# A change to a kernel

A Trainium2 kernel in Tile. Each change is traced through the code before it is run; then its result is given, and at the end why.

## The kernel

This version passes the check below. Parts that the changes do not touch are left out, as marked.

~~~python
import math
from contextlib import ExitStack
from collections import deque
from itertools import zip_longest
import concourse.bass as bass
import concourse.tile as tile
from concourse import mybir
from concourse._compat import with_exitstack
from concourse.masks import make_identity
F32 = mybir.dt.float32
U32 = mybir.dt.uint32
AF = mybir.ActivationFunctionType
ALU = mybir.AluOpType
AX = mybir.AxisListType
PSUM = bass.MemoryType.PSUM
P = 128
D = 256
S = 256
NH = 16
DH = 16
HG, HR = 4, 32
NQ = 120
EPS = 1e-5
NEG = -1.0e30
LOWEST = -3.0e38
PH, PK, PT = 8, 64, 10
PS = 13
HS = PH * PS
NHI, NLO = 128, 32
NE, FF = 8, 1024
R_W, R_FIRST, R_TOKEN, RW = 256, 258, 259, 260
WX = 2 * FF + FF // P + FF // P * D
C_XBQ, C_XBK, C_PBQ, C_ABQ, C_OCR, C_ABK, C_XBV, C_ABV, C_WCQ, C_WC, C_WQ = 0, 4, 8, 12, 16, 20, 24, 26, 28, 30, 32
N_COLV = C_WQ + 2
R_XBO, R_ABO, R_BL, R_BR, R_SC = 0, 256, 512, 768, 776
N_ROWV = R_SC + 3
@with_exitstack
def tile_decoder(ctx: ExitStack, tc: tile.TileContext, a: dict, out: bass.AP, last: int = 6):
    nc = tc.nc
    B = a["x"].shape[0]
    NT = 2 * B
    CAP = B * S
    serial = [0]
    def T(pool, shape, tag, dt=F32, bufs=None):
        serial[0] += 1
        return pool.tile(shape, dt, tag=tag, name=f"{tag}_{serial[0]}", bufs=bufs)
    def pool(stack, name, bufs=1, space=None):
        kw = {} if space is None else {"space": space}
        return stack.enter_context(tc.tile_pool(name=name, bufs=bufs, **kw))
    cst = pool(ctx, "cst")
    xt = []
    for b in range(B):
        t = T(cst, [P, 2, D], f"x{b}")
        nc.sync.dma_start(t, a["x"][b].rearrange("(t p) d -> p t d", p=P))
        xt.append(t)
    ident = T(cst, [P, P], "ident")
    make_identity(nc, ident)
    colv = T(cst, [P, N_COLV], "colv")
    nc.scalar.dma_start(colv, a["colv"])
    rowv = T(cst, [1, N_ROWV - R_BR], "rowv")
    nc.scalar.dma_start(rowv, a["rowv"][:, R_BR:N_ROWV])
    ones = T(cst, [1, P], "ones")
    nc.vector.memset(ones, 1.0)
    eps = T(cst, [P, 1], "eps")
    nc.vector.memset(eps, EPS)
    mv = T(cst, [P, NT, 2], "mv")
    rstd = T(cst, [P, NT], "rstd")
    def col(c, n=1):
        return colv[:, c : c + n]
    def row(c, n):
        return rowv[:, c - R_BR : c - R_BR + n]
    def long_row(pool_, c):
        t = T(pool_, [1, D], "long_row")
        nc.scalar.dma_start(t, a["rowv"][:, c : c + D])
        return t
    def moments(wk, b):
        for t in range(2):
            st = T(wk, [P, 6], "bnst")
            nc.vector.bn_stats(st, xt[b][:, t, :])
            nc.vector.bn_aggr(mv[:, 2 * b + t, :], st)
    def normalized(wk, b, bufs=None):
        xn = T(wk, [P, 2, D], "xn", bufs=bufs)
        for t in range(2):
            i = 2 * b + t
            nc.vector.tensor_scalar(
                xn[:, t, :], xt[b][:, t, :], mv[:, i, 0:1], rstd[:, i : i + 1], ALU.subtract, ALU.mult
            )
        return xn
    def fresh(wk, b, group=4, bufs=None, known=False):
        if b % group == 0:
            ts = range(2 * b, 2 * (b + group))
            if not known:
                for k in range(b, b + group):
                    moments(wk, k)
            std = T(wk, [P, 2 * group], f"std{group}")
            nc.scalar.activation(std, mv[:, ts.start : ts.stop, 1], AF.Sqrt, bias=eps)
            nc.vector.reciprocal(rstd[:, ts.start : ts.stop], std)
        return normalized(wk, b, bufs)
    def transposed(ps, xn, dst):
        pt = T(ps, [P, 2, 2, P], "t1")
        for dc in range(2):
            for t in range(2):
                nc.tensor.transpose(pt[:, dc, t, :], xn[:, t, dc * P : (dc + 1) * P], ident)
        nc.scalar.copy(dst, pt.rearrange("p c t n -> p c (t n)"))
    def project(o, w, c0, n, rhs, stop=True):
        for dc in range(2):
            nc.tensor.matmul(o, lhsT=w[:, dc, c0 : c0 + n], rhs=rhs[:, dc, :], start=dc == 0, stop=stop and dc == 1)
    def project_rows(o, xT, tok, w, c0, n, bias=None):
        nr = o.shape[0]
        if bias is not None:
            nc.tensor.matmul(o, lhsT=ones[:, 0:nr], rhs=bias, start=True, stop=False)
        for dc in range(2):
            nc.tensor.matmul(
                o, lhsT=xT[:, dc, tok], rhs=w[:, dc, c0 : c0 + n], start=bias is None and dc == 0, stop=dc == 1
            )
    def run(stages, n, gap, joint=(2, 3), side=None):
        with tc.manual_schedule(engines={mybir.EngineType.PE}):
            for v in range(n + len(stages) - 1):
                going = {i: stage(v - i) for i, stage in enumerate(stages) if 0 <= v - i < n}
                pairs = [going.pop(i) for i in joint if i in going]
                others = deque(going.values())
                def others_go(k):
                    while k and others:
                        g = others.popleft()
                        if next(g, 0) is None:
                            others.append(g)
                            k -= 1
                others_go(2)
                held = []
                for g in pairs:
                    step = next(g)
                    while step is None:
                        others_go(1)
                        step = next(g)
                    held.append(step)
                while held:
                    others_go(gap(v))
                    for pair in zip_longest(*(mms for mms, _ in held)):
                        for mm in pair:
                            if mm is not None:
                                mm()
                    for _, after in held:
                        after()
                    if side is not None and v >= side[0]:
                        next(side[1], None)
                    held = [step for step in (next(g, None) for g in pairs) if step is not None]
                others_go(-1)
    class Attention:
        abufs = 4
        def __init__(self, pools, prepare, ready, kts, causal=None, band=None, qbias=None, w=None, badd=None, then=None):
            self.wk, self.ps, self.psa, self.psb = pools
            self.prepare_, self.ready_, self.kts, self.causal, self.band = prepare, ready, kts, causal, band
            self.qbias, self.w, self.badd, self.then = qbias, w, badd, then
            self.c = {}
        def stages(self):
            return [self.prepare, self.ready, self.maxima, self.weigh, self.values, self.finish]
        def prepare(self, b):
            c = self.c[b] = {}
            yield from self.prepare_(b, c)
            nc.gpsimd.memset(c["q"][:, :, :, DH : DH + 1], 0.0)
            if self.badd is not None:
                nc.gpsimd.tensor_tensor(xt[b], xt[b], self.badd.unsqueeze(1).to_broadcast([P, 2, D]), ALU.add)
        def ready(self, b):
            c = self.c[b]
            yield from self.ready_(b, c)
            if "kT" not in c:
                c["kT"] = T(self.wk, [P, HG, S], "kT", bufs=3)
                yield from self.turned(c["kT"], c["k"])
            c["qT"] = T(self.wk, [P, HG, S], "qT", bufs=2)
            yield from self.turned(c["qT"], c["q"], self.qbias)
        def turned(self, dst, src, bias=None):
            for gp in range(0, HG, 2):
                pt = T(self.ps, [P, 2, 2, P], "t1")
                for g in range(2):
                    for t in range(2):
                        h = HG * (gp + g)
                        nc.tensor.transpose(
                            pt[:, g, t, :], src[:, t, h : h + HG, :].rearrange("p h r -> p (h r)"), ident
                        )
                pf = pt.rearrange("p g t n -> p g (t n)")
                if bias is None:
                    nc.scalar.copy(dst[:, gp : gp + 2, :], pf)
                else:
                    for g in range(2):
                        nc.scalar.activation(
                            dst[:, gp + g, :], pf[:, g, :], AF.Identity, bias=bias[:, gp + g : gp + g + 1]
                        )
                yield
        def scores(self, sc, lhs, ls, rhs, rs, g0, ng, rp):
            def one(r, g):
                rows_ = slice(HR * (rp + r), HR * (rp + r + 1))
                nc.tensor.matmul(
                    sc[0 : ls.stop - ls.start, r, g, 0 : rs.stop - rs.start],
                    lhsT=lhs[rows_, g0 + g, ls],
                    rhs=rhs[rows_, g0 + g, rs],
                    start=True,
                    stop=True,
                )
            return [lambda r=r, g=g: one(r, g) for g in range(ng) for r in range(2)]
        def maxima(self, b):
            c, wk = self.c[b], self.wk
            qT = c["qT"]
            for qt in range(2):
                qs = slice(qt * P, (qt + 1) * P)
                nk = sum(kn for k0, kn, q0 in self.kts if q0 < (qt + 1) * P)
                ng = 4 if nk <= P else 2
                for g0 in range(0, HG, ng):
                    for rp in (0, 2):
                        sc = T(self.psa, [P, 2, ng, 512 // ng], "sa")
                        mms = self.scores(sc, qT, qs, c["kT"], slice(0, nk), g0, ng, rp)
                        to = c["q"][:, qt, HG * g0 : HG * (g0 + ng), DH].rearrange("p (g r) -> p r g", r=HG)
                        to = to[:, rp : rp + 2, :]
                        def after(sc=sc, to=to, nk=nk, ng=ng):
                            if self.causal is None:
                                nc.vector.tensor_reduce(to, sc[:, :, :, 0:nk], AX.X, ALU.max)
                                return
                            own = T(wk, [P, 2, ng, P], "own", bufs=1)
                            for r in range(2):
                                nc.vector.tensor_tensor(
                                    own[:, r],
                                    sc[:, r, :, nk - P : nk],
                                    self.causal.unsqueeze(1).to_broadcast([P, ng, P]),
                                    ALU.add,
                                )
                            if nk == P:
                                nc.vector.tensor_reduce(to, own, AX.X, ALU.max)
                                return
                            m = T(wk, [P, 2, 2, ng], "m2")
                            nc.vector.tensor_reduce(m[:, 0], sc[:, :, :, 0 : nk - P], AX.X, ALU.max)
                            nc.vector.tensor_reduce(m[:, 1], own, AX.X, ALU.max)
                            nc.vector.tensor_tensor(to, m[:, 0], m[:, 1], ALU.max)
                        yield mms, after
        def weigh(self, b):
            c, wk = self.c[b], self.wk
            qmT = T(wk, [P, HG, S], "qmT")
            yield from self.turned(qmT, c["q"], self.qbias)
            c["pT"] = {}
            per = max(512 // (S - q0) for k0, kn, q0 in self.kts)
            for gp in range(0, HG, per):
                for kt in reversed(range(len(self.kts))):
                    k0, kn, q0 = self.kts[kt]
                    nq = S - q0
                    ng = 512 // nq
                    for g0 in range(gp, gp + per, ng):
                        for rp in (2, 0):
                            sc = T(self.psb, [P, 2, ng, nq], "sb")
                            mms = self.scores(sc, c["kT"], slice(k0, k0 + kn), qmT, slice(q0, S), g0, ng, rp)
                            pT = T(wk, [P, 2, ng, nq], "pT", bufs=self.pbufs)
                            for g in range(ng):
                                c["pT"][kt, g0 + g, rp] = pT, g
                            def after(sc=sc, pT=pT, kt=kt, kn=kn, ng=ng):
                                nc.scalar.activation(pT[0:kn], sc[0:kn], AF.Exp, scale=1.0 / math.sqrt(DH))
                                if self.causal is not None:
                                    own = pT[:, :, :, 0:P]
                                    nc.gpsimd.affine_select(
                                        own, own, pattern=[[0, 2], [0, ng], [1, P]], compare_op=ALU.is_ge, fill=0.0,
                                        base=0, channel_multiplier=-1,
                                    )
                                if self.band is not None:
                                    q1, n = self.band[kt]
                                    for r in range(2):
                                        own = pT[:, r, :, q1 : q1 + n]
                                        nc.gpsimd.tensor_tensor(
                                            own, own, self.bandf[:, kt, 0:n].unsqueeze(1).to_broadcast([P, ng, n]),
                                            ALU.mult,
                                        )
                            yield mms, after
        def values(self, b):
            c, wk, ps = self.c[b], self.wk, self.ps
            oS = T(wk, [P, HG, S], "oS", bufs=1)
            for g0 in range(0, HG, 2):
                oT = T(ps, [P, 2, S], "t2")
                for g in range(2):
                    for qt in range(2):
                        kts = [kt for kt in range(len(self.kts)) if self.kts[kt][2] <= qt * P]
                        for kt in kts:
                            k0, kn, q0 = self.kts[kt]
                            for r in range(HG):
                                pT, i = c["pT"][kt, g0 + g, r // 2 * 2]
                                nc.tensor.matmul(
                                    oT[HR * r : HR * (r + 1), g, qt * P : (qt + 1) * P],
                                    lhsT=c["v"][0:kn, kt, HG * (g0 + g) + r, :],
                                    rhs=pT[0:kn, r % 2, i, qt * P - q0 : (qt + 1) * P - q0],
                                    start=kt == kts[0],
                                    stop=kt == kts[-1],
                                )
                    yield
                nc.scalar.copy(oS[:, g0 : g0 + 2, :], oT)
                yield
            for t in range(2):
                ts = slice(t * P, (t + 1) * P)
                o = T(ps, [P, NH, HR], "t2")
                for g in range(HG):
                    nc.tensor.transpose(
                        o[:, HG * g : HG * (g + 1), :].rearrange("p h r -> p (h r)"), oS[:, g, ts], ident
                    )
                rs = T(wk, [P, NH], "rs")
                nc.vector.reciprocal(rs, o[:, :, DH])
                ao = T(wk, [P, NH, DH], "ao", bufs=self.abufs)
                nc.vector.tensor_tensor(ao, o[:, :, 0:DH], rs.unsqueeze(2).to_broadcast([P, NH, DH]), ALU.mult)
                c["ao", t] = ao
                yield
        def finish(self, b):
            c, wk, ps = self.c[b], self.wk, self.ps
            for t in range(2):
                aof = c["ao", t].rearrange("p h d -> p (h d)")
                pt = T(ps, [P, 2, P], "t2")
                for k in range(2):
                    nc.tensor.transpose(pt[:, k, :], aof[:, k * P : (k + 1) * P], ident)
                aoT = T(wk, [P, 2, P], "aoT")
                nc.scalar.copy(aoT, pt)
                c["aoT", t] = aoT
                yield
            for t in range(2):
                y = T(ps, [P, D], "t2")
                project_rows(y, c["aoT", t], slice(0, P), self.w, 0, D)
                nc.vector.tensor_add(xt[b][:, t, :], xt[b][:, t, :], y)
                yield
            if self.then is not None:
                self.then(b)
            del self.c[b]
    def ringed(pool_, shape, tag, n, value):
        ring = []
        for i in range(n):
            t = T(pool_, shape, f"{tag}{i}")
            nc.gpsimd.memset(t, value)
            ring.append(t)
        return ring
    def folded(st_pool, ps, w, bv, bo):
        bvb = T(st_pool, [P, 2, P], "bvb")
        nc.vector.tensor_copy(bvb, col(bv, 2).unsqueeze(2).to_broadcast([P, 2, P]))
        pb = T(ps, [P, D], "t1")
        for c in range(2):
            nc.tensor.matmul(pb, lhsT=bvb[:, c, :], rhs=w[:, c, :], start=c == 0, stop=False)
        nc.tensor.matmul(pb, lhsT=ones, rhs=long_row(st_pool, bo), start=False, stop=True)
        r = T(st_pool, [P, D], "brow")
        nc.vector.tensor_copy(r, pb)
        return r
    def done():
        for b in range(B):
            nc.sync.dma_start(out[b * S : (b + 1) * S, :].rearrange("(t p) d -> p t d", p=P), xt[b])
    rows = T(pool(ctx, "dr", 1, bass.MemoryType.DRAM), [NE * CAP, RW], "rows")
    EARLY = 3
# ... lines 344 to 350 left out
    shift = T(w0, [P, NT], "shift")
    for u in range(EARLY):
        units[u] = {"unit": u, "xnT": T(w0, [P, 2, P], f"xnT{u}")}
    found = [(T(w0, [P, 2 * PH, 16], f"v{i}"), T(w0, [P, 2 * PH, 16], f"vi{i}", U32)) for i in range(EARLY)]
    def scaling(us):
        nc.scalar.activation(rstd[:, us], mv[:, us, 1], AF.Sqrt, bias=eps)
        nc.vector.reciprocal(rstd[:, us], rstd[:, us])
        nc.vector.scalar_tensor_tensor(shift[:, us], mv[:, us, 0], -1.0, rstd[:, us], ALU.mult, ALU.mult)
    def front(u, res, wk, ps, psb, qtag=("qT",)):
        b, t = divmod(u, 2)
        xn = T(wk, [P, D], "xn", bufs=1)
# ... lines 362 to 369 left out
        yield
        pq = T(*psb(4, P))
        for c in range(4):
            project(pq[:, c, :], wq, c * P, P, xnT)
# ... lines 374 to 376 left out
        yield
        sc = res["sc"] = res.get("sc") or T(wk, [P, 2 * PH, PK], "sc", bufs=2)
        for c in range(0, 4, 2):
            pS = T(*psb(2, 2 * P))
            for k in range(2):
                nc.tensor.matmul(pS[:, k, :], lhsT=qT[:, c + k, :], rhs=keys12, start=True, stop=True)
            nc.scalar.copy(sc[:, 4 * c : 4 * c + 8, :].rearrange("p (c n) k -> p c (n k)", c=2), pS)
            yield
    def lists(res, wk, finer=False):
        sc = res["sc"]
        v, vi = res["v"], res["vi"] = found[res["unit"] % len(found)]
        for g0 in range(0, 2 * PH, 2):
            gs = (g0, g0 + 1)
            scratch = [T(wk, [P, PK], "scratch", bufs=2 if finer else 4) for _ in gs]
            for g in gs:
                nc.vector.max(out=v[:, g, 0:8], in_=sc[:, g, :])
            for g in gs:
                nc.vector.max_index(out=vi[:, g, 0:8], in_max=v[:, g, 0:8], in_values=sc[:, g, :])
            for g in gs:
                nc.vector.match_replace(
                    out=scratch[g - g0], in_to_replace=v[:, g, 0:8], in_values=sc[:, g, :], imm_value=LOWEST
                )
            if finer:
# ... lines 400 to 405 left out
    with ExitStack() as st:
# ... lines 407 to 427 left out
        AHEAD = 8
        items = [(0, b) for b in range(AHEAD)]
        for b in range(B):
            items.append((1, b))
            if b + AHEAD < B:
                items.append((0, b + AHEAD))
        place = {item: n for n, item in enumerate(items)}
        def self_prepare(b, c):
            xnT = T(wk, [P, 2, S], "xnT", bufs=1)
            transposed(ps, fresh(wk, b, bufs=1), xnT)
            yield
            k, q, v = c["k"], c["q"], c["v"] = ks[b % 2], qs[place[0, b] % 4], vs[place[0, b] % 5]
            for t in range(2):
                ts = slice(t * P, (t + 1) * P)
                pp = T(ps, [P, 2 * NH, 2, half], "t1")
                project_rows(pp.rearrange("p h s d -> p (h s d)"), xnT, ts, wa, 0, 2 * D)
                ra = T(wk, [P, 2 * NH, 2, half], "ra", bufs=1)
                rb = T(wk, [P, 2 * NH, 2, half], "rb", bufs=1)
                nc.vector.tensor_tensor(
                    ra.rearrange("p h s d -> p (h s) d"),
                    pp.rearrange("p h s d -> p (h s) d"),
                    rope[:, t, 0:1, :].to_broadcast([P, 4 * NH, half]),
                    ALU.mult,
                )
                for s in range(2):
                    nc.vector.tensor_tensor(
                        rb[:, :, s, :],
                        pp[:, :, 1 - s, :],
                        rope[:, t, 1 + s : 2 + s, :].to_broadcast([P, 2 * NH, half]),
                        ALU.mult,
                    )
                for i, to in enumerate((k, q)):
                    hs = slice(i * NH, (i + 1) * NH)
                    nc.gpsimd.tensor_tensor(
                        to[:, t, :, 0:DH],
                        ra[:, hs].rearrange("p h s d -> p h (s d)"),
                        rb[:, hs].rearrange("p h s d -> p h (s d)"),
                        ALU.add,
                    )
                yield
            pv = T(ps, [P, 2, D], "t1")
            for t in range(2):
                project_rows(pv[:, t, :], xnT, slice(t * P, (t + 1) * P), wa, 2 * D, D)
            nc.scalar.copy(v[:, :, :, 0:DH], pv.rearrange("p t (h d) -> p t h d", h=NH))
            yield
        def nothing(b, c):
            yield from ()
        def cross_prepare(b, c):
            cT = T(wk, [P, 2, NQ], "cT")
            nc.sync.dma_start(cT, a["ctxT"][b].rearrange("(c p) q -> p c q", p=P))
            xnT = T(wk, [P, 2, S], "xnT", bufs=1)
            transposed(ps, fresh(wk, b, 2, bufs=1, known=True), xnT)
            yield
            q, v = c["q"], c["v"] = qs[place[1, b] % 4], vs[place[1, b] % 5]
            pq = T(ps, [P, 2, D], "t1")
            for t in range(2):
                project_rows(pq[:, t, :], xnT, slice(t * P, (t + 1) * P), wx, 0, D)
            nc.scalar.copy(q[:, :, :, 0:DH], pq.rearrange("p t (h d) -> p t h d", h=NH))
            c["cT"] = cT
            yield
        def cross_ready(b, c):
            cT, v = c["cT"], c["v"]
            pk = T(ps, [P, HG, P], "t1")
            c["kT"] = T(wk, [P, HG, S], "kT", bufs=3)
            for g in range(HG):
                project(pk[:, g, 0:NQ], wx, D + g * P, P, cT)
            for g in range(HG):
                nc.scalar.activation(c["kT"][:, g, 0:NQ], pk[:, g, 0:NQ], AF.Identity, bias=col(C_XBK + g))
            yield
            pv = T(ps, [P, D], "t1")
            project_rows(pv[0:NQ], cT, slice(0, NQ), wx, 3 * D, D)
            nc.scalar.copy(v[0:NQ, 0, :, 0:DH], pv[0:NQ].rearrange("p (h d) -> p h d", h=NH))
            yield
        def first_units():
            yield
            for b in range((EARLY + 1) // 2):
                scaling(slice(2 * b, min(2 * b + 2, EARLY)))
            yield
            for u in range(EARLY):
                units[u]["sc"] = T(wk, [P, 2 * PH, PK], "sc", bufs=1)
                yield from front(u, units[u], wk, ps, lambda *shape: (ps, [P, *shape], "t1"), ("pqT", F32, 1))
                yield from lists(units[u], wk, True)
        wxo = wx[:, :, 4 * D : 5 * D]
        layers = [
            Attention(pools, self_prepare, nothing, [(0, P, 0), (P, P, P)], causal=causal, w=wo,
                then=lambda b: moments(wk, b),
            ),
            Attention(
                pools, cross_prepare, cross_ready, [(0, NQ, 0)], qbias=col(C_XBQ, HG), w=wxo,
                badd=folded(w1, ps, wxo, C_XBV, R_XBO), then=lambda b: moments(wk, b),
            ),
        ]
        for layer in layers:
            layer.pbufs, layer.abufs = 9, 3
        def both(i):
            return lambda n: layers[items[n][0]].stages()[i](items[n][1])
        def gap(v):
            return 3 if all(items[n][0] for n in (v - 2, v - 3) if 0 <= n < 2 * B) else 2
        run([both(i) for i in range(6)], 2 * B, gap, side=(place[1, (EARLY - 1) // 2] + 7, first_units()))
    if last == 2:
        return done()
    with ExitStack() as st:
        w3 = pool(st, "w3")
        w_dn = T(w3, [P, 2, NLO, NHI], "w_dn")
        w_up = T(w3, [P, NLO, D], "w_up")
        for dc in range(2):
            nc.sync.dma_start(w_dn[:, dc], a["p_dn"][dc * P : (dc + 1) * P])
        nc.sync.dma_start(w_up, a["p_up"])
        iota = T(w3, [P, PK], "iota")
        nc.gpsimd.iota(iota, pattern=[[1, PK]], base=0, channel_multiplier=0, allow_small_or_imprecise_dtypes=True)
        wk = pool(st, "wk3", 1)
        ps = pool(st, "ps3", 2, PSUM)
        ps2 = pool(st, "acc3", 1, PSUM)
        psb = pool(st, "big3", 1, PSUM)
        ps3 = pool(st, "wij3", 2, PSUM)
        NC = 16
        L = 4
        STEPS = NLO // L
        NA, NB = 2 * PT, (PT - 2) * 3
        def big(*shape):
            return psb, [P, *shape], "big"
        def choice(res):
            v, vi = res["v"], res["vi"]
            ix = T(wk, [P, 2 * PH, PT], "ix")
            nc.scalar.copy(ix, vi[:, :, 0:PT])
            v4 = v.rearrange("p (h s) k -> p h s k", s=2)
            ix4 = ix.rearrange("p (h s) k -> p h s k", s=2)
            def halves(u):
                return (
                    u[:, :, 0:NA].rearrange("p h (i j) -> p h i j", j=PT),
                    u[:, :, NA : NA + NB].rearrange("p h (i j) -> p h i j", j=3),
                )
            parts = ((0, 2, PT), (2, PT, 3))
            sums = T(wk, [P, PH, NA + NB], "sums")
            for o, (i0, i1, nj) in zip(halves(sums), parts):
                nc.vector.tensor_tensor(
                    o,
                    v4[:, :, 0, i0:i1].unsqueeze(3).to_broadcast([P, PH, i1 - i0, nj]),
                    v4[:, :, 1, 0:nj].unsqueeze(2).to_broadcast([P, PH, i1 - i0, nj]),
                    ALU.add,
                )
            bv = T(wk, [P, PH, 16], "bv")
            left = T(wk, [P, PH, NA + NB], "left")
            for hs in (range(0, 2), range(2, 5), range(5, PH)):
                for h in hs:
                    nc.vector.max(out=bv[:, h, 0:8], in_=sums[:, h, :])
                for h in hs:
                    nc.vector.match_replace(
                        out=left[:, h, :], in_to_replace=bv[:, h, 0:8], in_values=sums[:, h, :], imm_value=LOWEST
                    )
                for h in hs:
                    nc.vector.max(out=bv[:, h, 8:16], in_=left[:, h, :])
                if hs[-1] < PH - 1:
                    yield
            nc.vector.memset(bv[:, :, PT:16], LOWEST)
            ex = T(wk, [P, PH, NA + NB], "ex")
            nc.gpsimd.tensor_tensor(ex, sums, bv[:, :, 0:1].to_broadcast([P, PH, NA + NB]), ALU.subtract)
            nc.scalar.activation(ex, ex, AF.Exp)
            yield
            rest = T(wk, [P, PH, NA + NB], "rest")
            for h in range(PH):
                nc.vector.match_replace(
                    out=rest[:, h, :], in_to_replace=bv[:, h, 8:16], in_values=left[:, h, :], imm_value=LOWEST
                )
            on = rest
            nc.vector.tensor_scalar(on, rest, LOWEST, None, ALU.is_equal)
            yield
            X = T(wk, [P, 3, PH, NA + NB], "X")
            nc.vector.tensor_tensor(X[:, 0], on, ex, ALU.mult)
            for k in range(2):
                for o, m, (i0, i1, nj) in zip(halves(X[:, 1 + k]), halves(on), parts):
                    w = ix4[:, :, 0, i0:i1].unsqueeze(3) if k == 0 else ix4[:, :, 1, 0:nj].unsqueeze(2)
                    nc.vector.tensor_tensor(o, m, w.to_broadcast([P, PH, i1 - i0, nj]), ALU.mult)
            yield
            Xf = X.rearrange("p k h c -> p (k h) c")
            slots = T(wk, [P, 3, PH, PS], "slots", bufs=2)
            Sf = slots.rearrange("p k h s -> p (k h) s")
            def at(i, j):
                return i * PT + j if i < 2 else NA + (i - 2) * 3 + j
            def cells(i, j, n=1):
                return Xf[:, :, at(i, j) : at(i, j) + n]
            nc.scalar.copy(Sf[:, :, 0:1], cells(0, 0))
            nc.gpsimd.tensor_tensor(
                Sf[:, :, 1:9], cells(0, 1, 8), Xf[:, :, at(2, 0) : at(9, 0) + 1 : 3][:, :, ::-1], ALU.add
# ... lines 612 to 626 left out
        def turned(slots):
            wij = T(ps3, [HS, 3, P], "wij")
            for i in range(3):
                nc.tensor.transpose(wij[:, i, :], slots[:, i].rearrange("p h s -> p (h s)"), ident)
            w = T(wk, [HS, P], "w", bufs=2)
            nc.scalar.copy(w, wij[:, 0, :])
            return wij, w
        def places(turned, c):
# ... lines 635 to 637 left out
            for k in (1, 2):
# ... lines 639 to 644 left out
                )
                hot.append(t)
            nc.gpsimd.tensor_tensor(
                hot[1], hot[1], w[:, cs].unsqueeze(2).to_broadcast([HS, NC, PK]), ALU.mult
            )
            return hot
        def spread(gate, hot, c):
            hi, hj = hot
            pg = T(ps, [NHI, NC, NLO], "t1")
            for t in range(NC):
                for q in range(4):
                    i0, j0 = (q // 2) * NLO, (q % 2) * NLO
                    nc.tensor.matmul(
                        pg[q * NLO : (q + 1) * NLO, t, :],
                        lhsT=hi[:, t, i0 : i0 + NLO],
                        rhs=hj[:, t, j0 : j0 + NLO],
                        start=True,
                        stop=True,
                    )
            nc.scalar.copy(gate[:, :, c * NC : (c + 1) * NC].rearrange("p l t -> p t l"), pg)
        LAG = 2
        def dense(acc, xnT, gate, s, held):
            if s < STEPS:
                ph = T(ps, [NHI, L, P], "hid")
# ... lines 669 to 672 left out
                nc.gpsimd.tensor_tensor(hg, hg, gate[:, s * L : (s + 1) * L, :], ALU.mult)
                held.append(hg)
            if s >= LAG:
                hg = held.pop(0)
                for i in range(L):
                    l = (s - LAG) * L + i
                    nc.tensor.matmul(acc, lhsT=hg[:, i, :], rhs=w_up[:, l, :], start=l == 0, stop=l == NLO - 1)
        nc.sync.dma_start(out[CAP : CAP + P, :], a["zeros"][0:P, 0:D])
        for r in range(0, NE * CAP, 8 * P):
            nc.sync.dma_start(rows[r : r + 8 * P, :], a["zeros"])
        scaling(slice(EARLY, NT))
        hot = done_ = acc = None
        with tc.manual_schedule(engines={mybir.EngineType.PE, mybir.EngineType.DVE}):
            for v in range(EARLY - 2, NT + 3):
                for k in (v + 1, v):
                    if 0 <= k < NT:
                        units.setdefault(k, {"unit": k})
                listing = lists(units[v], wk) if EARLY <= v < NT else iter(())
                choosing = choice(units[v - 1]) if 0 <= v - 1 < NT else iter(())
                fronting = front(v + 1, units[v + 1], wk, ps, big) if EARLY <= v + 1 < NT else iter(())
                spreading, summing = units.get(v - 2), units.get(v - 3)
                if spreading is not None:
                    spreading["gate"] = T(wk, [NHI, NLO, P], "gate", bufs=2)
                if summing is not None:
                    held = []
                for s in range(STEPS):
                    if s == LAG and summing is not None:
                        acc = T(ps2, [P, D], "acc")
                    if summing is not None:
                        dense(acc, summing["xnT"], summing["gate"], s, held)
                    if s == STEPS - 1 and 0 <= v - 1 < NT:
                        units[v - 1]["turned"] = turned(units[v - 1]["slots"])
                    if s in (2, 3, 4, 5):
                        next(fronting, None)
                    now = hot
                    if s < STEPS - 1 and spreading is not None:
                        hot = places(spreading["turned"], s + 1)
                    elif s == STEPS - 1 and 0 <= v - 1 < NT:
                        hot = places(units[v - 1]["turned"], 0)
                    if spreading is not None:
                        spread(spreading["gate"], now, s)
                    next(choosing, None)
                    next(listing, None)
                    if s == 0 and done_ is not None:
                        b, t = divmod(v - 4, 2)
                        nc.vector.tensor_add(xt[b][:, t, :], xt[b][:, t, :], done_)
                if summing is not None:
                    for s in range(STEPS, STEPS + LAG):
                        dense(acc, summing["xnT"], summing["gate"], s, held)
                    done_ = acc
                    del units[v - 3]
# ... lines 724 to 727 left out
    with ExitStack() as st:
# ... lines 729 to 731 left out
        NBD = P + 2
# ... lines 733 to 758 left out
        def band_ready(b, c):
            xnT = c["xnT"]
            c["kT"] = T(wk, [P, HG, S], "kT", bufs=3)
            for g0 in range(0, HG, 2):
                pk = T(ps, [P, 2, S], "t1")
                for g in range(2):
                    project(pk[:, g, :], wa, D + (g0 + g) * P, P, xnT)
                for g in range(2):
                    nc.scalar.activation(c["kT"][:, g0 + g, :], pk[:, g, :], AF.Identity, bias=col(C_ABK + g0 + g))
                yield
# ... lines 769 to 773 left out
        layer.bandf, layer.pbufs = bandf, 14
        run(layer.stages(), B, lambda v: 2)
    if last == 4:
        return done()
    TS = 2 * P
    NTL = 2 * CAP // TS + NE - 1
    with ExitStack() as st:
# ... lines 781 to 790 left out
        ps = pool(s6, "ps5", 2, PSUM)
        def iota(shape, tag, step, base=0, by_row=0):
            t = T(w6, [P, shape], tag)
            nc.gpsimd.iota(
                t, pattern=[[step, shape]], base=base, channel_multiplier=by_row, allow_small_or_imprecise_dtypes=True
            )
            return t
# ... lines 798 to 802 left out
        tiles = iota(NTL, "tiles", 1)
# ... lines 804 to 810 left out
        pb = T(ps, [P, D], "t1")
        nc.tensor.matmul(pb, lhsT=ones, rhs=long_row(w4, R_BL), start=True, stop=True)
        badd = T(w4, [P, D], "badd")
        nc.vector.tensor_copy(badd, pb)
        free = [T(w6, [P, 2, NE], "free0")]
        nc.vector.tensor_copy(free[0][:, 0], regions)
        AHEAD = 3
        context = {}
        def load(b):
            cx = T(wk, [NQ, D], "cx", bufs=9)
            nc.sync.dma_start(cx, a["ctx"][b])
            cT = T(wk, [P, 2, NQ], "cT", bufs=5)
            nc.sync.dma_start(cT, a["ctxT"][b].rearrange("(c p) q -> p c q", p=P))
            context[b] = cx, cT
# ... lines 825 to 837 left out
        def flow(b):
# ... lines 839 to 858 left out
            for t in range(2):
                project_rows(p_s[:, t], xnT, slice(t * P, (t + 1) * P), qc, 0, NQ, qrow)
            nc.vector.tensor_reduce(nm, p_s, AX.X, ALU.max, negate=True)
            for t in range(2):
                nc.scalar.activation(
# ... lines 864 to 870 left out
            for t in range(2):
                nc.tensor.matmul(pm[:, t, :], lhsT=nm[:, t : t + 1], rhs=ident, start=True, stop=True)
            low = T(wk, [1, 1], "low")
            nc.vector.tensor_reduce(low, pm, AX.XY, ALU.min)
# ... lines 875 to 886 left out
            for t in range(2):
                nc.tensor.matmul(pb[:, t : t + 1], lhsT=be[:, t, :], rhs=bz, start=True, stop=True)
            batt = T(wk, [P, 2], "batt")
            nc.scalar.copy(batt, pb)
            yield
            pc = T(ps, [P, 2, S], "t2")
            for dc in range(2):
                nc.tensor.matmul(
                    pc[:, dc, :],
                    lhsT=cx[:, dc * P : (dc + 1) * P],
                    rhs=aT.rearrange("p t n -> p (t n)"),
                    start=True,
                    stop=True,
                )
            att = T(wk, [P, 2, S], "att")
            nc.scalar.copy(att, pc)
            both = T(wk, [P, 2, S], "both")
            nc.vector.tensor_tensor(both, xnT, pc, ALU.mult)
            yield
            pd = T(ps, [P, 2], "row")
# ... lines 907 to 924 left out
            for t in range(2):
                parts = [(u, w, c) for u, w in ((att, wl[:, 2:4]), (both, wl[:, 4:6]), (xnT, wb)) for c in range(2)]
                for i, (u, w, c) in enumerate(parts):
                    nc.tensor.matmul(
# ... lines 929 to 959 left out
            def over(u):
                return u.unsqueeze(2).to_broadcast([P, 2, NE])
# ... lines 962 to 978 left out
            def by_choice(u):
                return u.unsqueeze(1).to_broadcast([P, 2, 2, NE])
# ... lines 981 to 994 left out
            for i, w in enumerate((before_me, all_ones)):
                nc.tensor.matmul(pr[:, i], lhsT=w, rhs=either, start=True, stop=True)
            now = free.pop()
            then = T(w6, [P, 2, NE], f"free{(b + 1) % 2}")
            free.append(then)
            nc.vector.tensor_add(now[:, 1], now[:, 0], pr[:, 1, 0])
            nc.vector.tensor_add(then[:, 0], now[:, 1], pr[:, 1, 1])
            place = T(wk, [P, 2, NE], "place")
            nc.vector.tensor_add(place, now, pr[:, 0])
            got = T(wk, [P, 2, 2, 2, NE], "got")
            for i, u in enumerate((place, rw)):
                for k in range(2):
                    nc.vector.tensor_tensor(got[:, i, k], pick[:, k], u, ALU.mult)
# ... lines 1008 to 1015 left out
            nc.gpsimd.iota(
                xr[:, :, R_TOKEN], pattern=[[P, 2]], base=b * S, channel_multiplier=1,
                allow_small_or_imprecise_dtypes=True,
            )
            for t in range(2):
                for k in range(2):
# ... lines 1022 to 1026 left out
                    )
                    tc.declare_no_dep(ins.ins, group="rows", reason="no two tokens have one place")
                    tc.add_to_no_dep_group("rows", ins.ins)
            yield
# ... lines 1031 to 1037 left out
            for t in range(2):
                nc.tensor.matmul(y[:, t], lhsT=rT[:, t, :], rhs=b2, start=True, stop=True)
            nc.vector.tensor_add(xt[b], xt[b], y)
            nc.sync.dma_start(out[b * S : (b + 1) * S, :].rearrange("(t p) d -> p t d", p=P), xt[b])
        with tc.manual_schedule(engines={mybir.EngineType.PE}):
            going, turn = [], 0
            while going or turn < 2 * B:
                if turn % 2 == 0 and turn < 2 * B:
                    going.append(flow(turn // 2))
                going = [g for g in going if next(g, 0) is None]
                turn += 1
        if last == 5:
# ... lines 1050 to 1073 left out
        def by_tile(u):
            return u.unsqueeze(1).to_broadcast([P, NTL, NE])
        def of_tile(u, n=NE):
            return u.unsqueeze(2).to_broadcast([P, NTL, n])
# ... lines 1078 to 1106 left out
        def experts_tile(j):
# ... lines 1108 to 1115 left out
            for h in range(2):
# ... lines 1117 to 1141 left out
                nc.vector.tensor_add(toi, to, spare)
                ids.append(toi)
                share.append(sh)
            xT = T(wk, [P, 2, TS], "xT")
            nc.scalar.copy(xT, pt.rearrange("p c t n -> p c (t n)"))
# ... lines 1147 to 1170 left out
        OPEN = (NE - 1) // 2
# ... lines 1172 to 1176 left out
def arrays_of(np, v):
    f = np.float32
    def cols(u):
        return np.asarray(u).reshape(-1, P).T
    def rows(*us):
        return np.concatenate([np.asarray(u).reshape(1, -1) for u in us], axis=1)
# ... lines 1183 to 1186 left out
    def by_rows(u, behind=0.0):
        u = np.asarray(u)
        r = np.zeros((*u.shape[:-1], NH, HR), f)
        r[..., 0:DH] = u.reshape(*u.shape[:-1], NH, DH)
        r[..., DH] = behind
        return r.reshape(*u.shape[:-1], NH * HR)
    def qkvo(layer):
        w = [np.asarray(v[f"{layer}_W{n}"]).T for n in "qkvo"]
        return np.concatenate([w[0], by_rows(w[1]), w[2], w[3]], axis=1)
# ... lines 1196 to 1259 left out
    }
    return {n: np.ascontiguousarray(u) for n, u in arrays.items()}
def kernel(**inputs):
    import numpy as np
    import concourse.bacc as bacc
    from concourse.bass_utils import run_bass_kernel_spmd
    arrays = arrays_of(np, inputs)
    nc = bacc.Bacc("TRN2", target_bir_lowering=False, num_devices=1)
    aps = {
        n: nc.dram_tensor(f"in_{n}", u.shape, mybir.dt.from_np(u.dtype), kind="ExternalInput").ap()
        for n, u in arrays.items()
    }
    shape = arrays["x"].shape
    n = shape[0] * shape[1]
    out = nc.dram_tensor("out_y", (n + P, D), F32, kind="ExternalOutput").ap()
    with tile.TileContext(nc) as tc:
        tile_decoder(tc, aps, out)
    r = run_bass_kernel_spmd(nc, [{f"in_{n}": u for n, u in arrays.items()}], core_ids=[0])
    return r.results[0]["out_y"][:n].reshape(shape)
~~~

## The check

Each version is built for the chip and then run in the instruction-level simulator with its race detector on. The run must end, and the outputs must be finite and agree with the reference within bounds. A version can fail by a data race, a semaphore race, a deadlock, NaN or inf, wrong values, a read of memory that it has not written, or a refusal by the build. The simulator fills memory that was never written with NaN and refuses most reads of bytes that still belong to an earlier tile. Tile gives a tile its slot at its first write; tiles of one tag take their slots in the order in which the code first writes them, while other ready work may be reordered; a deadlock over slots is found when the kernel is built.

## Change 1, to the kernel above

~~~diff
--- before.py
+++ after.py
@@ -113,12 +113,14 @@
             nc.tensor.matmul(
                 o, lhsT=xT[:, dc, tok], rhs=w[:, dc, c0 : c0 + n], start=bias is None and dc == 0, stop=dc == 1
             )
-    def run(stages, n, gap, joint=(2, 3), side=None):
+    def run(stages, n, gap, joint=(2, 3), side=None, alone=None):
         with tc.manual_schedule(engines={mybir.EngineType.PE}):
             for v in range(n + len(stages) - 1):
                 going = {i: stage(v - i) for i, stage in enumerate(stages) if 0 <= v - i < n}
                 pairs = [going.pop(i) for i in joint if i in going]
                 others = deque(going.values())
+                if alone is not None:
+                    alone[0] = len(pairs) == 1
                 def others_go(k):
                     while k and others:
                         g = others.popleft()
@@ -133,6 +135,8 @@
                         others_go(1)
                         step = next(g)
                     held.append(step)
+                if alone is not None and alone[0]:
+                    held.append(next(pairs[0]))
                 while held:
                     others_go(gap(v))
                     for pair in zip_longest(*(mms for mms, _ in held)):
@@ -143,10 +147,16 @@
                         after()
                     if side is not None and v >= side[0]:
                         next(side[1], None)
-                    held = [step for step in (next(g, None) for g in pairs) if step is not None]
+                    following = [(g, next(g, None)) for g in pairs]
+                    pairs = [g for g, step in following if step is not None]
+                    held = [step for g, step in following if step is not None]
+                    if alone is not None and len(held) == 1:
+                        alone[0] = True
+                        held += [step for step in (next(pairs[0], None),) if step is not None]
                 others_go(-1)
     class Attention:
         abufs = 4
+        alone = [False]
         def __init__(self, pools, prepare, ready, kts, causal=None, band=None, qbias=None, w=None, badd=None, then=None):
             self.wk, self.ps, self.psa, self.psb = pools
             self.prepare_, self.ready_, self.kts, self.causal, self.band = prepare, ready, kts, causal, band
@@ -206,7 +216,7 @@
                 ng = 4 if nk <= P else 2
                 for g0 in range(0, HG, ng):
                     for rp in (0, 2):
-                        sc = T(self.psa, [P, 2, ng, 512 // ng], "sa")
+                        sc = T(self.psa, [P, 2, ng, 512 // ng], "sb" if self.alone[0] and rp else "sa")
                         mms = self.scores(sc, qT, qs, c["kT"], slice(0, nk), g0, ng, rp)
                         to = c["q"][:, qt, HG * g0 : HG * (g0 + ng), DH].rearrange("p (g r) -> p r g", r=HG)
                         to = to[:, rp : rp + 2, :]
@@ -243,7 +253,7 @@
                     ng = 512 // nq
                     for g0 in range(gp, gp + per, ng):
                         for rp in (2, 0):
-                            sc = T(self.psb, [P, 2, ng, nq], "sb")
+                            sc = T(self.psb, [P, 2, ng, nq], "sa" if self.alone[0] and not rp else "sb")
                             mms = self.scores(sc, c["kT"], slice(k0, k0 + kn), qmT, slice(q0, S), g0, ng, rp)
                             pT = T(wk, [P, 2, ng, nq], "pT", bufs=self.pbufs)
                             for g in range(ng):
@@ -522,8 +532,11 @@
         def both(i):
             return lambda n: layers[items[n][0]].stages()[i](items[n][1])
         def gap(v):
-            return 3 if all(items[n][0] for n in (v - 2, v - 3) if 0 <= n < 2 * B) else 2
-        run([both(i) for i in range(6)], 2 * B, gap, side=(place[1, (EARLY - 1) // 2] + 7, first_units()))
+            return 2 if not any(items[n][0] for n in (v - 2, v - 3) if 0 <= n < 2 * B) else 3
+        run(
+            [both(i) for i in range(6)], 2 * B, gap, side=(place[1, (EARLY - 1) // 2] + 7, first_units()),
+            alone=layers[0].alone,
+        )
     if last == 2:
         return done()
     with ExitStack() as st:
~~~

### Trace

1. Hunks in order. `run` gains `alone` and sets `alone[0] = len(pairs) == 1` per visit. After the first steps are fetched, a lone generator gives a second. At the end of a trip finished generators leave `pairs`, and a single survivor again gives two steps. `Attention` gains the class list `alone = [False]`. `maxima` takes tag "sb" for rp 2 when alone, from `self.psa`; `weigh` takes "sa" for rp 0 when alone, from `self.psb`. `gap` gives 3 for mixed visits where it gave 2. The call passes `layers[0].alone`.

2. Step counts. Causal `maxima`: qt 0 has nk=128, ng=4, 2 steps; qt 1 has nk=256, ng=2, 4 steps; 6 in all. Cross `maxima`: nk=120, ng=4, 2+2=4. Causal `weigh`: per=4, kt 1 has nq=128, ng=4, 2 steps; kt 0 has ng=2, 4 steps; 6. Cross `weigh`: per=2, two gp of 2 steps; 4. All are even, and `rp` alternates.

3. Can a lone generator lack a second step, so that the bare `next(pairs[0])` raises StopIteration or returns None? At v=2 only `maxima` of item 0 exists, with 6 steps. At v=2B+2 only `weigh` of the last cross item exists; its two `turned` Nones are consumed by `while step is None`, leaving real steps. The bare call is safe, and the later call has a default and a filter.

4. Which tag does each held step get? Mixed visit, maxima 6 and weigh 4: after four trips the fifth maxima step (qt 1, g0=2, rp 0) was made with the flag False, tag "sa". The flag then turns True and the sixth, rp 2, takes "sb". Maxima 4 and weigh 6: the fifth weigh step is rp 2, "sb"; the sixth is rp 0, "sa". In a visit alone from the start, maxima alternates sa, sb and weigh sb, sa. The two held tiles always have different tags. On the next visit the flag is rewritten before any generator moves.

5. Does the flag leak into the band layer, whose `run` has no `alone`? The last visit v=2B+4 has only `finish`, so `len(pairs)` is 0 and the flag becomes False. Closed by that assignment.

6. Are the PSUM writes legal? A score tile is 2*512 fp32, 4 KiB, two banks, r choosing the bank. Row group rp+r goes to bank r of its tile. With two tiles held, row groups 0 and 1 land in one pair of banks, 2 and 3 in the other: no two row tiles share a bank in a trip. The Trainium skill's PSUM page says different row tiles must not access one bank at the same time. Each matmul has start and stop both True, so clearing bits over the bank loses no partial sum. On reuse of the slot the reader in `after` stands between the two sets of writes.

7. Do the tags lie in one pool? `T(self.psa, ..., "sb")` uses the existing slot only if `psa` and `psb` name one pool. The lines forming `pools` (407 to 427) are left out. If separate, two more 4 KiB tags would be wanted, four banks of eight. "t1" and "t2" tiles are one bank each, and their buffer count is unseen, so the total cannot be formed. The edit exchanges tags alone and not pools, which fits one shared pool, but no printed line closes it.

8. PE is manually ordered; can `pT` (9 slots) now deadlock? Exp of a new pT needs a slot freed by `values` matmuls, and a later score in the same PSUM slot needs that exp. Causal values hold 6: two are freed at the second `next` of `values`, the others at the fifth. Cross values hold 4. Worst mixed case is v=10: maxima item 8 cross, weigh item 7 causal, values item 6 causal. New pT 4 needs values call 2; new 6 needs call 5.

9. By hand for v=10, gap 3. `others_go(2)`: prepare 1, ready 1. Two weigh Nones: values 1, finish 1. Trip 1: prepare 2, ready 2, values 2. Trip 2: finish 2, prepare ends, ready 3, values 3. Trip 3: finish 3, ready 4, values 4. Trip 4: finish 4, ready ends, values 5, finish ends, values 6. Trip 5 holds new 5 and 6 together. Call 5 precedes trip 4's scores in PE order, so every slot needed is freed by earlier PE work.

10. Other visits. Weigh causal after values cross: 4+5=9, new 6 needs call 2, issued in trip 1. Weigh cross after values causal: new 4 needs call 2, also trip 1. Cross after cross: 8 of 9. Pure causal visits keep gap 2 and six trips. v=2B+2 holds 4+4. No wait points forward.

11. Do the single-buffer tiles suffer from two held steps? `own` has bufs=1, and each `after` makes and consumes its own before the next; DVE alone reads it. `ao` has 3: the second new one needs finish call 1, issued before trip 1. `kT` with 3 covers ready, maxima, weigh; `qT` with 2 covers ready, maxima; rings of 4 and 5 are per visit. Faster others within a visit do not cross visits, since `others_go(-1)` drains anyway.

12. Fewer trips advance `side` less often: does `first_units` still finish? Start is place[1,1]+7=17. A mixed visit falls from 6 trips to 5, the last lone visit from 4 to 2. B is not printed. For B=16 mixed visits are v=17..26, cross-cross v=27..33, lone v=34: before 60+28+4=92, now 50+28+2=80. Printed yields are 2 in front, then per unit four in `front`, and `lists` has eight groups; its finer yields lie partly in left-out lines. With two per group the need is 2+3*20=62, under 80. A shortfall would leave `found` unwritten for `choice`; this rests on unseen B and yields, but the reckoned margin is comfortable.

13. Weighing. Generators, tags, bank use, pT slots and flag reset all close. Riskiest new access is the second score tile under the exchanged tag; its distinctness is closed by `"sa" if self.alone[0] and not rp else "sb"` with alternating rp. The remaining risks are a bank shortage if the pools are separate (a refusal), then an unfinished side generator. The forecast is a pass with moderate confidence.

Verdict before the run: it passes the check (chance of passing: 69 in 100).

### Result

The version passed the check. It also gave the right result on a Trainium2 chip.

## Why change 1 passed

A near version deadlocked:

~~~text
DeadlockException: Deadlock detected!
Tile cT_668_3014 (needed by I-3015, InstDMACopy from kernel.py::485) is waiting for a slot of tag 'cT' of pool 'wk1' (bufs=2); all of that tag's slots are held by cT_428_1860, cT_561_2482.
Tile xn_181_681 (needed by I-682, InstTensorScalarPtr from kernel.py::85) is waiting for a slot of tag 'xn' of pool 'wk1' (bufs=1); all of that tag's slots are held by xn_125_448.
Tile sa_104_357 (needed by I-376, InstMatmult from kernel.py::200) is waiting for a slot of tag 'sa' of pool 'sc1' (bufs=1); all of that tag's slots are held by sa_103_356.
If the tiles on a line above must be live at the same time, raise bufs= for their tag or give some of them another tag.
[cut]
~~~

From that version to this one:

~~~diff
--- before.py
+++ after.py
@@ -121,5 +121,5 @@
                 others = deque(going.values())
                 if alone is not None:
-                    alone[0] = False
+                    alone[0] = len(pairs) == 1
                 def others_go(k):
                     while k and others:
@@ -136,4 +136,6 @@
                         step = next(g)
                     held.append(step)
+                if alone is not None and alone[0]:
+                    held.append(next(pairs[0]))
                 while held:
                     others_go(gap(v))
~~~

The riskiest place is a visit with one score generator, where `run` fetches two steps and issues both sets of matmuls before either `after`. Tag `sa` has bufs=1, so the two held tiles must carry different tags. `maxima` chooses `"sb" if self.alone[0] and rp else "sa"`, which separates them only if the flag is True when the rp 2 step is fetched.

`alone[0] = len(pairs) == 1` sets the flag before the first fetch, and `held.append(next(pairs[0]))` makes the first pair steps 1 and 2. All step counts (6 or 4) are even, so every later pair keeps that alignment.

The near version starts with False and one step. Step 2 (rp 2) is fetched with the flag False and takes `sa`; only then is the flag raised, and step 3 (rp 0) takes `sa` again. Step 3's matmuls are interleaved with step 2's, ahead of the `after` that would free the slot. That matches `sa_104_357` waiting while `sa_103_356` holds the slot; the consecutive serials fit two back-to-back fetches, likely in visit v=2, which the message does not name. Its `cT` and `xn` lines are likely consequences. The rule comes from the message and the code; nothing of the near version reached a chip.

The trace in hindsight. Step 4 decided it, with step 3: pairs start at rp 0 in `maxima`, at rp 2 in `weigh`, and the flag is True before the second step of each lone pair is fetched.

Step 10 is false: "Pure causal visits keep gap 2 and six trips". Visit v=2 has only item 0's `maxima`, so its six steps run in three trips.

Step 13 gives an insufficient reason: "distinctness is closed by" the tag expression "with alternating rp". The near version has both and still collides; the flag must also be True when the step that takes the other tag is fetched. By the printed code the early flag alone would separate steps 2 and 3.

Step 7 rested on left-out pool lines, step 12 on an unseen B and unseen yields. The pass settles that the build finds space and that the side generator did enough for the checked run.

To carry over. When a loop begins to hold two steps whose tiles alternate between single-slot tags, check for every pair that the selecting flag is already set when the step that must take the other tag is fetched, including the first visit with one generator. Where the flag is raised only between the two fetches, the pair must also start on the step whose tag does not depend on the flag.
